# A change to a kernel

A Trainium2 kernel in raw Bass. Each change is traced through the code before it is run; then its result is given, and at the end why.

## The inputs

From the reference program:

~~~python
kernel_name = 'mk_gps_d2_gnn_r8_21a7ee'
~~~

The reference program's inputs, by name, type and shape:

~~~text
x: float32 [1250, 512]
src: int32 [20000]
dst: int32 [20000]
edge_attr_8: float32 [20000, 8]
L0_gnn_ln_g: float32 [512]
L0_gnn_ln_b: float32 [512]
L0_gnn_Wq: float32 [512, 512]
L0_gnn_bq: float32 [512]
L0_gnn_Wk: float32 [512, 512]
L0_gnn_bk: float32 [512]
L0_gnn_Wv: float32 [512, 512]
L0_gnn_bv: float32 [512]
L0_gnn_W1: float32 [512, 512]
L0_gnn_b1: float32 [512]
L0_gnn_W2: float32 [512, 512]
L0_gnn_b2: float32 [512]
L0_mix_Wqkv: float32 [1536, 512]
L0_mix_Wout: float32 [512, 512]
L0_mix_bout: float32 [512]
L0_ffn_Wg: float32 [512, 8]
L0_ffn_bg: float32 [8]
L0_ffn_W1: float32 [8, 512, 256]
L0_ffn_b1: float32 [8, 256]
L0_ffn_W2: float32 [8, 256, 512]
L0_ffn_b2: float32 [8, 512]
L1_gnn_W1l: float32 [512, 512]
L1_gnn_b1l: float32 [512]
L1_gnn_W1r: float32 [512, 512]
L1_gnn_W2l: float32 [512, 512]
L1_gnn_b2l: float32 [512]
L1_gnn_W2r: float32 [512, 512]
L1_gnn_ln1_w: float32 [512]
L1_gnn_ln1_b: float32 [512]
L1_gnn_ln2_w: float32 [512]
L1_gnn_ln2_b: float32 [512]
L1_mix_Wq: float32 [512, 512]
L1_mix_Wk: float32 [512, 512]
L1_mix_Wv: float32 [512, 512]
L1_mix_Wo: float32 [512, 512]
L1_mix_bo: float32 [512]
L1_mix_proj: float32 [266, 64]
L1_ffn_Wg: float32 [512, 16]
L1_ffn_bg: float32 [16]
L1_ffn_We: float32 [16, 512, 512]
L1_ffn_be: float32 [16, 512]
~~~

## The kernel

This version passes the check below. Parts that the changes do not touch are left out, as marked.

~~~python
from collections import namedtuple
from contextlib import ExitStack
import concourse.bass as bass
from concourse import mybir
import numpy as np
P = 128
N = 1250
D = 512
E = 20000
H = 8
HD = D // H
NT = 10
NP = NT * P
LAST = N - (NT - 1) * P
KC = D // P
GRP = [(0, 4), (4, 4), (8, 2)]
CH = [(0, 512), (512, 512), (1024, 256)]
EP = 125
ET = E // EP
ST = 176
TILES = 166
# ... lines 22 to 28 stand in the diff
BLOCKS = (2 * N + EXP0 * (P - 1)) // P
EXP1 = 16
SCALE = float(HD) ** -0.5
BIG = 1.0e30
LN_EPS = 1e-5
F32 = mybir.dt.float32
F32R = mybir.dt.float32r
BF16 = mybir.dt.bfloat16
F16 = mybir.dt.float16
I32 = mybir.dt.int32
# ... lines 39 to 42 left out
def constants():
    i = np.arange(P)
    c = np.zeros((P, 1056 + BITS), np.float32)
# ... lines 46 to 61 left out
    c[:, 1056:1056 + BITS] = 2.0 ** np.arange(BITS)
    return c, np.broadcast_to(np.arange(NP, dtype=np.float16), (P, NP)).copy()
class Build:
    def __init__(self, nc, a, out):
        self.nc, self.a, self.out, self.stage = nc, a, out, 0
        self.where = {}
    def over(self, name, new, shape, dt=F32, words=0):
        return self.nc.alloc_sbuf_tensor_at(f"s{self.stage}_{new}", shape, dt, offset=self.where[name] + 4 * words)
    def tools(self, ctx, sems):
        nc = self.nc
        self.stage = n = self.stage + 1
        def sb(name, shape, dt=F32):
            self.where[name] = -(-nc.sbuf_base // 32) * 32
            return ctx.enter_context(nc.sbuf_tensor(f"s{n}_{name}", shape, dt))
        ps = lambda name, shape, dt=F32: ctx.enter_context(nc.psum_tensor(f"s{n}_{name}", shape, dt))
        self.held = held = []
        ctx.callback(self.clear, held)
        s = namedtuple("Semaphores", sems)(*[self.semaphore(f"{n}_{self.stage}") for n in sems.split()])
        return sb, ps, s
# ... lines 81 to 84 left out
    def semaphore(self, name):
        self.held.append(self.nc.alloc_semaphore(name))
        return self.held[-1]
def chain(eng, sem):
    n = [0]
    def link(ins):
        n[0] += 1
        ins.then_inc(sem, 1)
        eng.wait_ge(sem, n[0])
# ... lines 94 to 129 left out
        last = nc.tensor.transpose(dst[:, t * P:(t + 1) * P], rows[:, t0 + t, c * P:(c + 1) * P], ident)
    fill.done(last)
class Norm:
# ... lines 133 to 135 left out
    def stats(self, link, rows, stats_sem):
# ... lines 137 to 156 left out
class RowNorm:
# ... lines 158 to 160 left out
    def stats(self, dve, link, rows, n):
# ... lines 162 to 177 left out
def row_chunks(w):
    return w.rearrange("(c p) n -> p c n", p=P)
def bcast(v, parts=P):
    return v.rearrange("(a n) -> a n", a=1).broadcast_to([parts, v.shape[0]])
def prepare(b, top):
    nc, a = b.nc, b.a
    psb, _, _ = b.tools(top, "")
    b.cst = psb("cst", [P, 1056 + BITS])
    b.iota_h = psb("iota_h", [P, NP], F16)
    b.starts = psb("starts", [1, 16], I32)
    b.steps = psb("steps", [1, TILES // BITS + 1], I32)
    b.cols = psb("cols", [P, 28])
    b.deg = psb("deg", [P, NT])
    b.few = psb("few", [1, 1], I32)
    b.R0 = psb("R0", [P, NT, D])
    b.xnT = psb("xnT", [P, KC, NP])
    b.rs = psb("rs", [P, NT])
    b.q_dram = nc.dram_tensor("q_dram", (NP, D), F32).ap()
    b.k_dram = nc.dram_tensor("k_dram", (NP, D), F32).ap()
    b.v_dram = nc.dram_tensor("v_dram", (NP, D), F32).ap()
    b.rec_dram = nc.dram_tensor("rec_dram", (P * ST, RW), F32).ap()
# ... lines 199 to 206 stand in the diff
    b.rowid = rowid = psb("rowid", [EP, ET], I32)
    b.ids_i = ids_i = psb("ids_i", [EP, 2, ET], I32)
    with ExitStack() as ctx:
        sb, ps, s = b.tools(ctx, "cst_in iota_in x_in ids_in ew_in gb_in zeroed stats roots root2 scaled xn tp tp_free onehot "
                                "chain_v counted offs_ps based pairs mm mm_free ids rec_ready pad_ready zero_in "
                                "pad_out kv_sb consts lnb")
        w_in = [b.semaphore(f"w_in{i}") for i in range(2)]
        kv_out = [b.semaphore(f"kv_out{i}") for i in range(4)]
        WB = EP + 2 * LO
        oh = sb("oh", [P, ET, HI + LO], BF16)
# ... lines 217 to 222 stand in the diff
        hist_reg = sb("hist", [P, LO * ET], BF16)
        hist = hist_reg[:HI, :].rearrange("p (l t) -> p l t", l=LO)
        lnb = b.over("hist", "lnb", [P, KC, P])
        cum_reg = sb("cum", [P, LO * ET])
        cum = cum_reg[:HI, :].rearrange("p (l t) -> p l t", l=LO)
        w = [sb("w0", [P, KC, D]), cum_reg[:, 0:KC * D].rearrange("p (c n) -> p c n", c=KC)]
# ... lines 229 to 233 left out
        before = sb("before", [EP, EP], BF16)
        picks = [sb(f"pick{i}", [EP, 3, WB]) for i in range(2)]
        hilo = b.over("pick0", "hilo", [EP, 2, ET], I32)
        off = sb("off", [HI, 4])
        off_i = sb("off_i", [HI, 2], I32)
        place_f = sb("place_f", [EP, 12])
        pos = sb("pos", [EP, 3, 12], I32)
        bank = [ps(f"bank{i}", [P, D]) for i in range(8)]
        totals = bank[7]
        FULL = (NT - 1) * P
# ... lines 244 to 249 stand in the diff
        fills_after = lambda g: FILLS[2 * (g - 2):2 * (g - 1)] if g >= 2 else []
        block = ctx.enter_context(nc.Block())
        @block.sync
        def _(sp):
            sp.dma_start(ids_i[:, 0, :], a["src"].rearrange("(p t) -> p t", p=EP)).then_inc(s.ids_in, 16)
            sp.dma_start(cst[:, :], a["c_cst"]).then_inc(s.cst_in, 16)
            sp.dma_start(ids_i[:, 1, :], a["dst"].rearrange("(p t) -> p t", p=EP)).then_inc(s.ids_in, 16)
            sp.dma_start(b.R0[:, 0:NT - 1, :], a["x"][0:FULL].rearrange("(t p) d -> p t d", p=P)).then_inc(s.x_in, 16)
            sp.wait_ge(s.zeroed, 1)
            sp.dma_start(b.R0[0:LAST, NT - 1, :], a["x"][FULL:N]).then_inc(s.x_in, 16)
            sp.dma_start(b.cols[:, :], a["c_cols"]).then_inc(s.gb_in, 16)
            sp.wait_ge(s.pad_ready, 1)
            for j in range(4):
                sp.dma_start(b.rec_dram.rearrange("(p t) w -> p t w", p=P)[:, j * ST // 4:(j + 1) * ST // 4, :],
                             pad[:, :, :]).then_inc(s.pad_out, 16)
            sp.dma_start(rec[:, :, 4:RW], a["edge_attr_8"].rearrange("(p t) h -> p t h", p=EP)).then_inc(s.ew_in, 16)
            sp.dma_start(w[0][:, :, :], row_chunks(a[PROJ[0][0]])).then_inc(w_in[0], 16)
            sp.dma_start(bias[:, 0, :], bcast(a[PROJ[0][1]])).then_inc(w_in[0], 16)
            sp.dma_start(b.iota_h[:, :], a["c_iota"]).then_inc(s.iota_in, 16)
# ... lines 269 to 274 stand in the diff
                    sp.wait_ge(s.kv_sb, n + 1)
                    sp.dma_start(PROJ[i][2][j * P:(j + 1) * P, :], kvs[:, n % 4, :]).then_inc(kv_out[n % 4], 16)
            for i in range(4):
                sp.wait_ge(kv_out[i], 16 * len(range(i, 2 * NT, 4)))
            sp.wait_ge(s.iota_in, 16)
        @block.gpsimd
        def _(pool):
            nc.gpsimd.memset(pad[:, :, :], 0.0).then_inc(s.zero_in, 1)
            pool.wait_ge(s.zero_in, 1)
            nc.gpsimd.memset(ohT[64:HI + LO, :, EP:WB], 0.0).then_inc(s.zero_in, 1)
# ... lines 285 to 289 left out
            pool.wait_ge(s.ew_in, 16)
            pool.wait_ge(s.pad_out, 64)
            for t in range(SORTED_EARLY):
                if t % 12 == 0:
                    pool.wait_ge(s.ids, t // 12 + 1)
                nc.gpsimd.indirect_dma_start(
                    out=b.rec_dram, out_offset=bass.IndirectOffsetOnAxis(ap=rowid[:, t:t + 1], axis=0),
                    in_=rec[:, t, :], in_offset=None).then_inc(b.scattered, 16)
        @block.scalar
        def _(act):
            n = [0]
            def take():
                n[0] += 1
                act.wait_ge(s.tp, n[0])
                return bank[(n[0] - 1) % 4]
            for k in range(HISTS):
                src = take()
                nc.scalar.activation(hist[:, :, 32 * k:32 * k + 32], src[:HI, :].rearrange("p (t l) -> p l t", t=32),
                                     ACT.Copy).then_inc(s.tp_free, 1)
            act.wait_ge(s.stats, 1)
            nc.scalar.activation(ln[:, 0, :], ln[:, 0, :], ACT.Sqrt).then_inc(s.roots, 1)
            for g in range(TURNS):
                src = take()
                nc.scalar.activation(ohT[:, 8 * g:8 * g + 8, 0:EP],
                                     src[:, :].bitcast(BF16)[:HI + LO, :].rearrange("p (t e) -> p t e", t=8)[:, :, 0:EP],
                                     ACT.Copy).then_inc(s.tp_free, 1)
            act.wait_ge(s.stats, 2)
            nc.scalar.activation(ln[:, 3, :], ln[:, 3, :], ACT.Sqrt).then_inc(s.root2, 1)
            act.wait_ge(s.scaled, 1)
            act.wait_ge(s.pad_out, 64)
            for t in range(NT):
                nc.scalar.activation(xn[:, t, :], b.R0[:, t, :], ACT.Identity, scale=ln[:, 1, t:t + 1],
                                     bias=ln[:, 2, t:t + 1]).then_inc(s.xn, 1)
            act.wait_ge(s.gb_in, 16)
            for t0, nt in GRP:
                for c in range(KC):
# ... lines 326 to 328 left out
                    nc.scalar.activation(b.xnT[:, c, cols], src[:, 0:nt * P], ACT.Copy).then_inc(s.tp_free, 1)
        @block.vector
        def _(dve):
            link = chain(dve, s.chain_v)
            v = nc.vector
            v.memset(b.R0[96:P, NT - 1, :], 0.0).then_inc(s.zeroed, 1)
            dve.wait_ge(s.ids_in, 32)
            v.tensor_scalar(hilo[:, 0, :], ids_i[:, 0, :], 4, None, ALU.logical_shift_right)
            link(v.tensor_scalar(hilo[:, 1, :], ids_i[:, 0, :], LO - 1, None, ALU.bitwise_and))
            dve.wait_ge(s.cst_in, 16)
            QT = ET // 4
            for part in range(4):
                t = slice(part * QT, (part + 1) * QT)
                v.tensor_tensor(oh[:EP, t, 0:HI], hilo[:, 0, t].unsqueeze(2).broadcast_to([EP, QT, HI]),
                                cst[:EP, 256:256 + HI].unsqueeze(1).broadcast_to([EP, QT, HI]), ALU.is_equal)
                v.tensor_tensor(oh[:EP, t, HI:], hilo[:, 1, t].unsqueeze(2).broadcast_to([EP, QT, LO]),
                                cst[:EP, 256 + HI:256 + HI + LO].unsqueeze(1).broadcast_to([EP, QT, LO]),
                                ALU.is_equal).then_inc(s.onehot, 1)
            v.tensor_copy(identb[:, :], ident).then_inc(s.consts, 1)
            v.tensor_scalar(before[:, :], cst[:EP, 128:128 + EP], cst[:EP, 603:604], None, ALU.is_lt)
            dve.wait_ge(s.x_in, 32)
            for t in range(NT):
                last = v.bn_stats(st[:, t, :], b.R0[:, t, :])
# ... lines 352 to 355 left out
            v.tensor_scalar_add(ln[:, 0, :], mv[:, :, 1], LN_EPS).then_inc(s.stats, 1)
            dve.wait_ge(s.tp_free, HISTS)
            link(v.tensor_tensor_scan(cum.rearrange("p l t -> p (l t)"), hist.rearrange("p l t -> p (l t)"),
                                      hist.rearrange("p l t -> p (l t)"), 0.0, ALU.add, ALU.max))
            link(v.tensor_copy(off[:, 0:1], cum[:, LO - 1, ET - 1:ET]))
            v.engine_nop().then_inc(s.counted, 1)
            dve.wait_ge(s.roots, 1)
# ... lines 363 to 365 left out
            v.engine_nop().then_inc(s.scaled, 1)
# ... lines 367 to 381 left out
            v.tensor_copy(rec[:, :, 2].bitcast(I32), ids_i[:, 1, :])
            v.tensor_copy(rec[:, :, 3], ids_i[:, 0, :])
            link(v.tensor_scalar(hilo[:, 0, :], ids_i[:, 0, :], P - 1, None, ALU.bitwise_and))
            link(v.tensor_copy(rec[:, :, 0], hilo[:, 0, :]))
            v.engine_nop().then_inc(s.rec_ready, 1)
            n = [0]
            def place(g):
                t0 = 12 * g
                nt = sum(k for _, k in GROUPS[g])
                for t, k in GROUPS[g]:
                    src = bank[4 + n[0] % 4][:EP, 0:k * WB].rearrange("p (t e) -> p t e", t=k)
# ... lines 393 to 395 left out
                    v.scalar_tensor_tensor(out=pick[:, 0:k, 0:EP], in0=src[:, :, 0:EP], scalar=1.5,
                                           in1=before[:, :].unsqueeze(1).broadcast_to([EP, k, EP]), op0=ALU.is_ge, op1=ALU.mult)
                    v.tensor_tensor(pick[:, 0:k, EP:WB].rearrange("p t (i l) -> p t i l", i=2),
                                    src[:, :, EP:WB].rearrange("p t (i l) -> p t i l", i=2),
                                    oh[:EP, t:t + k, HI:].unsqueeze(2).broadcast_to([EP, k, 2, LO]), ALU.mult).then_inc(s.mm_free, 1)
# ... lines 401 to 408 left out
            def project(i, t):
# ... lines 410 to 412 left out
                if t < 0:
                    dve.wait_ge(w_in[i], 32)
# ... lines 415 to 425 left out
            link(v.tensor_tensor(ln[:, 3, :], mv[:, :, 1], ln[:, 1, :], ALU.mult))
            link(v.tensor_tensor(ln[:, 3, :], ln[:, 3, :], ln[:, 1, :], ALU.mult))
            link(v.tensor_scalar_add(ln[:, 3, :], ln[:, 3, :], LN_EPS))
            v.engine_nop().then_inc(s.stats, 1)
            place(1)
            dve.wait_ge(s.gb_in, 16)
            v.tensor_copy(lnb[:, :, :], b.cols[:, KC:2 * KC].unsqueeze(2).broadcast_to([P, KC, P])).then_inc(s.lnb, 1)
            for t in range(NT):
                dve.wait_ge(s.xn, t + 1)
                v.tensor_tensor(b.R0[:, t, :], b.R0[:, t, :], xn[:, t, :], ALU.add)
            dve.wait_ge(s.root2, 1)
            link(v.reciprocal(b.rs[:, :], ln[:, 3, :]))
            for g in range(2, len(GROUPS)):
                place(g)
                for i, t in fills_after(g):
                    project(i, t)
        @block.tensor
        def _(pe):
            n, m = [0], [0]
            def take():
                n[0] += 1
                if n[0] > 4:
                    pe.wait_ge(s.tp_free, n[0] - 4)
# ... lines 449 to 454 left out
            for k in range(HISTS):
                dst = take()
                for i in range(32):
                    t = 32 * k + i
                    if t % (ET // 4) == 0:
                        pe.wait_ge(s.onehot, 1 + t // (ET // 4))
                    last = nc.tensor.matmul(dst[:HI, i * LO:(i + 1) * LO], oh[:EP, t, 0:HI], oh[:EP, t, HI:], start=True, stop=True)
                last.then_inc(s.tp, 1)
            pe.wait_ge(s.consts, 1)
            for g in range(TURNS):
                dst = take()
                for i in range(8):
                    last = nc.tensor.transpose(dst[:, :].bitcast(BF16)[:HI + LO, i * P:i * P + EP], oh[:EP, 8 * g + i, :],
                                               identb[:EP, :EP])
                last.then_inc(s.tp, 1)
# ... lines 470 to 477 left out
            pe.wait_ge(s.tp_free, n[0])
            pe.wait_ge(s.based, 1)
            def places(g):
                for t0, k in GROUPS[g]:
                    dst = fill()
                    for i in range(k):
                        last = nc.tensor.matmul(dst[:EP, i * WB:(i + 1) * WB], ohT[:, t0 + i, 0:EP], ohT[:, t0 + i, :],
# ... lines 485 to 488 left out
            for t0, nt in GRP:
                pe.wait_ge(s.xn, t0 + nt)
                for c in range(KC):
                    dst = take()
                    for t in range(nt):
                        last = nc.tensor.transpose(dst[:, t * P:(t + 1) * P], xn[:, t0 + t, c * P:(c + 1) * P], ident)
                    last.then_inc(s.tp, 1)
            for g in range(2, len(GROUPS)):
                places(g)
                if g == 2:
                    pe.wait_ge(s.lnb, 1)
                    pe.wait_ge(s.tp_free, n[0])
                for i, t in fills_after(g):
                    if t < 0:
                        pe.wait_ge(w_in[i], 32)
                    dst = fill()
                    for c in range(KC):
                        last = nc.tensor.matmul(dst[:, :], lnb[:, c, :] if t < 0 else xgT[:, c, t * P:(t + 1) * P], w[i][:, c, :],
                                                start=(c == 0), stop=(c == KC - 1))
                    last.then_inc(s.mm, 1)
def linear_attention(b, top):
    nc, a, cst = b.nc, b.a, b.cst
    ident = cst[:, 0:128]
# ... lines 512 to 522 stand in the diff
        qT = sb("qT", [P, KC, NP])
        nmax = sb("nmax", [P, KC])
# ... lines 525 to 549 stand in the diff
                sp.dma_start(deg_dram[i].rearrange("(h l) -> h l", l=LB), deg_hl[i * HB:(i + 1) * HB, i * LB:(i + 1) * LB]
                             ).then_inc(s.deg_out, 16)
            sp.wait_ge(s.deg_out, 48)
# ... lines 553 to 560 stand in the diff
        def _(pool):
            for t in range(SORTED_EARLY, ET):
                nc.gpsimd.indirect_dma_start(
                    out=b.rec_dram, out_offset=bass.IndirectOffsetOnAxis(ap=b.rowid[:, t:t + 1], axis=0),
                    in_=b.rec[:, t, :], in_offset=None).then_inc(b.scattered, 16)
            pool.wait_ge(b.scattered, 16 * ET)
        @block.tensor
        def _(pe):
            na, nd = [0], [0]
            def fill_a():
                n = na[0]
                na[0] += 1
                if n >= 4:
                    pe.wait_ge(s.fa_free, n - 3)
                return bank[n % 4]
# ... lines 576 to 581 stand in the diff
                    pe.wait_ge(s.fd_free, n - 3)
                return bank[4 + n % 4]
            def rows(dst, wi, t, sem):
                for c in range(KC):
                    last = nc.tensor.matmul(dst[:, :], b.xnT[:, c, t * P:(t + 1) * P], w[wi][:, c, :], start=(c == 0), stop=(c == KC - 1))
                last.then_inc(sem, 1)
            pe.wait_ge(w_in[1], 16)
            for m in range(KC):
                for c0, cw in CH:
# ... lines 591 to 594 left out
                    last.then_inc(s.fa, 1)
            pe.wait_ge(s.dst_oh, 1)
            for t, k in THREES:
                last = nc.tensor.matmul(bank[7][:k * HB, 0:k * LB], oh_hi[:EP, t * HB:(t + k) * HB],
                                        oh_lo[:EP, t:t + k, :], start=(t == 0), stop=(k < 3), skip_group_check=True)
            last.then_inc(s.dst_ps, 1)
            pe.wait_ge(w_in[0], 16)
            pe.wait_ge(w_in[2], 16)
            for t in range(NT):
                rows(fill_d(), 0, t, s.fd)
                rows(fill_a(), 2, t, s.fa)
            for m in range(KC):
                pe.wait_ge(s.kexp, m + 1)
                for t0, nt in GRP:
                    dst = fill_a()
                    for t in range(nt):
                        last = nc.tensor.transpose(dst[:, t * P:(t + 1) * P], kT[:, m, (t0 + t) * P:(t0 + t + 1) * P], ident)
                    last.then_inc(s.fa, 1)
            for t0, nt in GRP:
                pe.wait_ge(s.qn, t0 + nt)
                for m in range(KC):
# ... lines 616 to 618 left out
                    last.then_inc(s.fa, 1)
            pe.wait_ge(s.v_in, NT)
            pe.wait_ge(s.krow, 3 * KC)
            for m in range(KC):
# ... lines 623 to 626 left out
                last.then_inc(s.fd, 1)
            pe.wait_ge(s.qT_in, 3 * KC)
            for m in range(KC):
                pe.wait_ge(s.ctx_in, m + 1)
                for c0, cw in CH:
                    dst = fill_a()
                    nc.tensor.matmul(dst[:, 0:cw], cx[:, m, :], qT[:, m, c0:c0 + cw], start=True, stop=True).then_inc(s.fa, 1)
# ... lines 634 to 636 left out
        def _(act):
            n = [0]
            def empty(out, shape, sem):
                act.wait_ge(s.fa, n[0] + 1)
# ... lines 641 to 646 left out
            for m in range(KC):
                for c0, cw in CH:
                    empty(kT[:, m, c0:c0 + cw], cw, None)
            for m in range(KC):
                act.wait_ge(s.kmax, m + 1)
                nc.scalar.activation(kT[:, m, 0:N], kT[:, m, 0:N], ACT.Exp, bias=nmax[:, m:m + 1],
# ... lines 653 to 659 left out
            for m in range(KC):
                for t0, nt in GRP:
# ... lines 662 to 664 left out
            for t0, nt in GRP:
# ... lines 666 to 669 left out
            for m in range(KC):
                for c0, cw in CH:
                    empty(b.xnT[:, m, c0:c0 + cw], cw, None)
            act.wait_ge(s.fa_free, n[0])
        @block.vector
        def _(dve):
# ... lines 676 to 684 stand in the diff
            link(nc.vector.tensor_reduce(steps[:, WORDS * BITS:], by_word, AX.X, ALU.add))
            nc.vector.tensor_copy(b.steps[:, :], steps[:, WORDS * BITS:])
            nc.vector.tensor_tensor(oh_hi[:EP, :].rearrange("p (t h) -> p t h", h=HB), hilo[:, 0, :].unsqueeze(2).broadcast_to([EP, ET, HB]),
                                    cst[:EP, 128:128 + HB].unsqueeze(1).broadcast_to([EP, ET, HB]), ALU.is_equal)
            nc.vector.tensor_tensor(oh_lo[:EP, :, :], hilo[:, 1, :].unsqueeze(2).broadcast_to([EP, ET, LB]),
                                    cst[:EP, 128:128 + LB].unsqueeze(1).broadcast_to([EP, ET, LB]),
                                    ALU.is_equal).then_inc(s.dst_oh, 1)
            for m in range(KC):
                dve.wait_ge(s.fa_free, 3 * (m + 1))
                nc.vector.memset(kT[:, m, N:NP], 0.0)
                nc.vector.tensor_reduce(nmax[:, m:m + 1], kT[:, m, 0:N], AX.X, ALU.max, negate=True).then_inc(s.kmax, 1)
            heads = lambda x: x.rearrange("p (h d) -> p h d", h=H)
            each = lambda x: x.unsqueeze(2).broadcast_to([P, H, HD])
# ... lines 698 to 704 left out
            for t in range(NT):
                dve.wait_ge(s.fd, t + 1)
# ... lines 707 to 716 left out
            for m in range(KC):
                dve.wait_ge(s.fd, NT + m + 1)
                nc.vector.scalar_tensor_tensor(out=cx[:, m, :], in0=bank[4 + (NT + m) % 4][:, 0:P], scalar=rsum[:, m:m + 1],
# ... lines 720 to 727 left out
    b.sort.close()
def groups_of(b, pe):
    at = pe.alloc_register()
    pe.reg_mov(at, 0)
    for t in range(TILES):
        if t:
            pe.reg_add(at, at, (b.words[t // BITS] >> (t % BITS)) & 1)
        yield t, pe.snap(at, min_val=0, max_val=NT - 1)
    pe.free_register(at)
def edge_scores(b, top):
    nc, a = b.nc, b.a
    psb, _, _ = b.tools(top, "")
    b.AT = psb("AT", [P, NT, NP], F32R)
    b.AT_dram = nc.dram_tensor("AT_dram", (P, NT, NP), F32).ap()
    b.vals = psb("vals", [P, NT, D])
    b.den = psb("den", [P, NT, 3 * H])
    b.fold = top.enter_context(ExitStack())
    psb, _, _ = b.tools(b.fold, "")
    b.w12 = psb("w12", [P, KC, D])
    b.b12 = psb("b12", [P, D])
    b.mid = top.enter_context(ExitStack())
    psb, _, _ = b.tools(b.mid, "")
    b.recs = psb("recs", [P, ST, RW])
    b.W = psb("W", [P, ST, H])
    b.identb = psb("identb", [P, P], BF16)
    b.w12_in = b.semaphore("w12_in")
    b.w1T, b.w2 = b.over("AT", "w1T", [P, KC, D], F32, KC * NP), b.over("AT", "w2", [P, KC, D], F32, KC * (NP + D))
    with ExitStack() as ctx:
        sb, ps, s = b.tools(ctx, "loaded loaded1 qh ql identb zeroed ids idsT dist away ohT qe prod red wv_in vs vs_free v_sb")
        KB = 8
        arrived = [b.semaphore(f"k_in{i}") for i in range(KB)]
        qh, ql = sb("qh", [P, NT, D], F32R), sb("ql", [P, NT, D], F32R)
        q_rows = b.q_rows
# ... lines 761 to 765 left out
        v_out = [b.semaphore(f"v_out{i}") for i in range(2)]
# ... lines 767 to 779 left out
        def _(sp):
# ... lines 781 to 783 left out
            sp.dma_start(wv[:, :, :], row_chunks(a["L0_gnn_Wv"])).then_inc(s.wv_in, 16)
            sp.dma_start(bv[:, :], bcast(a["L0_gnn_bv"])).then_inc(s.wv_in, 16)
            sp.wait_ge(s.ql, NT)
            sp.dma_start(b.w2[:, :, :], row_chunks(a["L0_gnn_W2"])).then_inc(b.w12_in, 16)
# ... lines 788 to 791 left out
            sp.dma_start(b.w1T[:, :, :], row_chunks(a["L0_gnn_W1T"])).then_inc(b.w12_in, 16)
# ... lines 793 to 806 left out
        def _(act):
# ... lines 808 to 815 left out
            for j in range(NT):
                nc.scalar.activation(qh[:, j, :], q_rows[:, j, :], ACT.Copy).then_inc(s.qh, 1)
            act.wait_ge(s.zeroed, 1)
# ... lines 819 to 824 left out
        def _(dve):
            nc.vector.tensor_copy(b.identb[:, :], cst[:, 0:128]).then_inc(s.identb, 1)
            nc.vector.memset(idsT[1][:, :], 0.0).then_inc(s.zeroed, 1)
            nc.vector.memset(W[:, TILES:ST, :], 0.0)
            for j in range(NT):
                dve.wait_ge(s.qh, j + 1)
                nc.vector.tensor_tensor(ql[:, j, :], q_rows[:, j, :], qh[:, j, :], ALU.subtract).then_inc(s.ql, 1)
# ... lines 832 to 903 left out
def edge_softmax(b, top):
    nc, cst = b.nc, b.cst
    G = ST // 16
    with ExitStack() as ctx:
        sb, ps, s = b.tools(ctx, "c srep_s tpw tps evac ends sel selc carried squared minus back spread tb fin less fw fw_free row1")
# ... lines 909 to 924 left out
        bank = [ps(f"sb{i}", [P, D]) for i in range(8)]
# ... lines 926 to 936 left out
        def _(dve):
            link = chain(dve, s.c)
            v = nc.vector
            v.tensor_copy(srep[:, :, :, :], recs[:, 0:ST, 3].rearrange("p (t g) -> p g t", t=16).unsqueeze(2).broadcast_to([P, G, H, 16])).then_inc(s.srep_s, 1)
# ... lines 941 to 996 left out
        def _(pool):
            nc.gpsimd.tensor_copy(b1[:, :, :], b.cols[:, 8:8 + KC].unsqueeze(2).broadcast_to([P, KC, P])).then_inc(s.row1, 1)
# ... lines 999 to 1064 left out
def edge_sums(b, top):
    nc = b.nc
    with ExitStack() as ctx:
        sb, ps, s = b.tools(ctx, "zeroed made0 made1 oh0 oh1 used ready kept counts rounded stored split cv")
        VB = 8
        arrived = [b.semaphore(f"v_in{i}") for i in range(VB)]
# ... lines 1071 to 1100 left out
        def _(dve):
            link = chain(dve, s.cv)
            nc.vector.memset(zeros[:, :], 0.0).then_inc(s.zeroed, 1)
# ... lines 1104 to 1111 left out
            for t in range(TILES):
# ... lines 1113 to 1119 left out
                nc.vector.tensor_scalar(ohf[i][:, :], b.cst[:, 128:256], recs[:, t, 0:1], None, ALU.is_equal).then_inc(oh_s[i], 1)
                dve.wait_ge(arrived[t % VB], 16 * (t // VB + 1))
                nc.vector.tensor_tensor(vw[i][:, :].rearrange("p (h d) -> p h d", h=H),
                                        vbuf[t % VB][:, :].rearrange("p (h d) -> p h d", h=H),
                                        W[:, t, :].unsqueeze(2).broadcast_to([P, H, HD]), ALU.mult).then_inc(made[i], 1)
# ... lines 1125 to 1138 left out
        def _(act):
# ... lines 1140 to 1143 left out
            act.wait_ge(s.zeroed, 1)
# ... lines 1145 to 1169 left out
def expert_in(sp, b, e):
    sp.dma_start(b.wall[:, e, 0:2 * D].rearrange("p (c n) -> p c n", c=KC), row_chunks(b.a["L0_ffn_W1"][e])).then_inc(b.wall_in, 16)
    sp.dma_start(b.wall[:, e, 2 * D:4 * D].rearrange("p (c n) -> p c n", c=2), row_chunks(b.a["L0_ffn_W2"][e])).then_inc(b.wall_in, 16)
# ... lines 1173 to 1175 left out
def block_in(nc, b, k, out, x_in):
    nc.gpsimd.indirect_dma_start(out=out, out_offset=None, in_=b.x_rows,
                                 in_offset=bass.IndirectOffsetOnAxis(ap=b.rows[:, k:k + 1], axis=0)).then_inc(x_in[k % 4], 16)
def attention_out(b, top):
# ... lines 1180 to 1182 left out
    psb, _, _ = b.tools(b.route, "")
# ... lines 1184 to 1188 left out
    b.wall_in = b.semaphore("wall_in")
    with ExitStack() as ctx:
        sb, ps, s = b.tools(ctx, "fa fa_free fd fd_free fv fv_half fv_free lg lg_free pf pf_free b_in listed routed g_in normed biased stats sd scaled xf cv cp "
                                "consts expd shifted sums hot inv rows stored kept w12h w12l woh wol wo_used mixh mixl vTl")
        EARLY = 4
        wo_in = [b.semaphore(f"wo_in{c}") for c in range(KC)]
# ... lines 1195 to 1229 left out
        bank = [ps(f"bank{i}", [P, D]) for i in range(8)]
        _, _, z = b.tools(ctx, "xt xts hid hb gel ht hts sec ysb wl_in")
        XB, YB = 4, 3
        x_in = [b.semaphore(f"x_in{i}") for i in range(XB)]
        y_out = [b.semaphore(f"y_out{i}") for i in range(YB)]
        over = lambda name, shape, words: b.over("xnT", name, shape, F32, words)
# ... lines 1236 to 1244 left out
        vals, R0, mixT = b.vals, b.R0, b.xnT
# ... lines 1246 to 1249 left out
        def _(sp):
# ... lines 1251 to 1254 left out
            sp.dma_start(wg[:, :, :], row_chunks(a["L0_ffn_Wg"])).then_inc(s.g_in, 16)
# ... lines 1256 to 1260 left out
            for t in range(NT):
                if t == NT - 1:
                    sp.wait_ge(s.fd, NT)
# ... lines 1264 to 1267 left out
            for k in range(BLOCKS):
                sp.wait_ge(z.ysb, k + 1)
                sp.dma_start(y_slots[k * P:(k + 1) * P, :], y[k % YB][:, :]).then_inc(y_out[k % YB], 16)
                if k == 2:
                    sp.wait_ge(s.routed, 1)
                    sp.dma_start(b.wl[:, :, :], row_chunks(a["L1_gnn_W1lT"])).then_inc(z.wl_in, 16)
# ... lines 1274 to 1279 left out
        def _(pool):
# ... lines 1281 to 1291 left out
            def biased(t):
                nc.gpsimd.tensor_tensor(R0[:, t, :], R0[:, t, :], bias[:, 0, :], ALU.add).then_inc(s.biased, 1)
# ... lines 1294 to 1307 left out
        def _(dve):
# ... lines 1309 to 1311 left out
            def weigh(t):
                v.tensor_tensor(vals[:, t, :].rearrange("p (h d) -> p h d", h=H), vals[:, t, :].rearrange("p (h d) -> p h d", h=H),
                                rden[:, t, :].unsqueeze(2).broadcast_to([P, H, HD]), ALU.mult).then_inc(s.normed, 1)
# ... lines 1315 to 1330 left out
            def low(t):
                src = turned_v.take()
                if t >= 2:
                    dve.wait_ge(s.fd, t - 1)
# ... lines 1335 to 1429 left out
            v.tensor_tensor(in_block[:, :, :], wide(hi[:, 1, :], 2 * NT, NB), iota[:, 0:NB].unsqueeze(1).broadcast_to([P, 2 * NT, NB]),
                            ALU.is_equal).then_inc(s.hot, 1)
# ... lines 1432 to 1479 left out
        def _(act):
            turned_v = Emptier(act, bank[0:2], s.fv, s.fv_half)
            full = Emptier(act, bank[2:3], s.fa, s.fa_free)
            def high(t):
                src = turned_v.take()
                if t >= 2:
                    act.wait_ge(s.fd, t - 1)
# ... lines 1487 to 1494 left out
            for t in range(NT + 1):
                if t:
                    norm.apply(act, vals[:, t - 1, :], R0[:, t - 1, :], t - 1).then_inc(s.xf, 1)
# ... lines 1498 to 1532 left out
        def _(pe):
            fv = Filler(pe, bank[0:2], s.fv, s.fv_free)
            fa = Filler(pe, bank[2:3], s.fa, s.fa_free)
            fd = Filler(pe, bank[3:5], s.fd, s.fd_free)
# ... lines 1537 to 1597 left out
            def turn_x(k):
                pe.wait_ge(x_in[k % XB], 16 * (k // XB + 1))
# ... lines 1600 to 1645 left out
def sage(b, top):
    nc, a, cst = b.nc, b.a, b.cst
    ident = cst[:, 0:128]
    with ExitStack() as ctx:
        sb, ps, s = b.tools(ctx, "fa fa_free fy fy_half fy_free fd fd_free stats sd scaled xn z_in hn hw hb h1 cv  "
                                "mid at_in w_in b_in lnv_in x3a wv_in wk_in whi wll wrl xf xlo x_out xh xl wvh wvl wkh wkl fv fv_free b2_in c24 cbt cbs b_hi b_st bb bbs acc")
        sb("w_reg", [P, 5 * D])
# ... lines 1653 to 1662 left out
        xT_in = [b.semaphore(f"xT_in{i}") for i in range(len(CH))]
# ... lines 1664 to 1666 left out
        bank = [ps(f"bank{i}", [P, D]) for i in range(8)]
        R0, xn, xnT, AT = b.R0, b.vals, b.xnT, b.AT
        GB = 4
        g_in = [b.semaphore(f"g_in{i}") for i in range(GB)]
# ... lines 1671 to 1694 left out
        def _(sp):
# ... lines 1696 to 1700 left out
            for i in range(2):
                if i:
# ... lines 1703 to 1706 left out
                    sp.dma_start(wl[:, :, :], row_chunks(a["L1_gnn_W2lT"])).then_inc(s.w_in, 16)
                    for c in range(KC):
                        sp.dma_start(wr[c], a["L1_gnn_W2rT"][c * P:(c + 1) * P, :]).then_inc(s.w_in, 16)
# ... lines 1710 to 1716 left out
            sp.wait_ge(s.fd, 3 * NT)
            sp.dma_start(wv[:, :, :], row_chunks(a["L1_mix_Wv"])).then_inc(s.wv_in, 16)
# ... lines 1719 to 1722 left out
            sp.wait_ge(s.fd, 4 * NT)
            sp.dma_start(wk[:, :, :], row_chunks(a["L1_mix_Wk"])).then_inc(s.wk_in, 16)
        @block.tensor
        def _(pe):
            fa = Filler(pe, bank[:2], s.fa, s.fa_free)
            fy = Filler(pe, bank[2:4], s.fy, s.fy_free)
            fd = Filler(pe, bank[4:6], s.fd, s.fd_free)
# ... lines 1730 to 1745 left out
            def turn(layer, t):
                pe.wait_ge((s.xn, s.h1)[layer], t + 1)
# ... lines 1748 to 1798 left out
        def _(act):
            fa = Emptier(act, bank[:2], s.fa, s.fa_free)
# ... lines 1801 to 1804 left out
            def h_in(t):
# ... lines 1806 to 1809 left out
                act.wait_ge(s.fd, 2 * NT + t - 1 if t >= 2 else NT)
# ... lines 1811 to 1822 left out
            for t in range(NT + 2):
                if t < NT:
                    norm.root(act, t)
                    norm.apply(act, xn[:, t, :], R0[:, t, :], t).then_inc(s.xn, 1)
# ... lines 1827 to 1829 left out
            for layer, rows in ((0, h), (1, xn)):
# ... lines 1831 to 1837 left out
                for t in range(NT + 1):
# ... lines 1839 to 1842 left out
                    if layer == 0 and 2 <= t < 2 + KC:
                        act.wait_ge(s.w_in, 16 * (KC + 1))
# ... lines 1845 to 1867 left out
        def _(dve):
# ... lines 1869 to 1871 left out
            fd = Emptier(dve, bank[4:6], s.fd, s.fd_free)
# ... lines 1873 to 1882 left out
            def h_low(t):
                dve.wait_ge(s.fa_free, NT + t + 1)
                if t >= 2:
                    dve.wait_ge(s.fd, 2 * NT + t - 1)
                v.tensor_tensor(xlo[t % 2][:, :, :], xf[:, :, :], xhi[t % 2][:, :, :], ALU.subtract).then_inc(s.xlo, 1)
            def y_low_and_z(layer, t):
# ... lines 1889 to 1894 left out
                dve.wait_ge(s.fd_free, fd.n)
                dve.sem_inc(s.z_in, 1)
            def expert_sums(t):
# ... lines 1898 to 1906 left out
                v.tensor_tensor(R0[:, t, :], R0[:, t, :], bank[6 + t % 2][:, :], ALU.add).then_inc(s.bbs, 1)
# ... lines 1908 to 1952 left out
        def _(pool):
# ... lines 1954 to 1974 left out
            for t in range(NT):
                pool.wait_ge(s.h1, t + 1)
                nc.gpsimd.tensor_tensor(R0[:, t, :], R0[:, t, :], h[:, t, :], ALU.add).then_inc(s.mid, 1)
            pool.wait_ge(s.lnv_in, 64)
            for t in range(NT + 1):
                if t < NT:
                    biased(1, t)
                if t:
                    pool.wait_ge(s.hb, NT + t)
                    pool.wait_ge(s.mid, t)
                    nc.gpsimd.tensor_tensor(R0[:, t - 1, :], R0[:, t - 1, :], xn[:, t - 1, :], ALU.add).then_inc(s.x3a, 1)
def performer(b, top):
# ... lines 1987 to 1991 left out
    with ExitStack() as ctx:
        sb, ps, s = b.tools(ctx, "w_in whs wls p_in p_zero ones_in bo biased cv "
# ... lines 1994 to 2009 left out
        cx = b.over("v_reg", "cx", [P, 36, HD])
# ... lines 2011 to 2026 left out
        we_in = [b.semaphore(f"we_in{c}") for c in range(KC)]
# ... lines 2028 to 2036 left out
        bank = [ps(f"bank{i}", [P, D]) for i in range(8)]
        R0 = b.R0
# ... lines 2039 to 2042 left out
        def _(sp):
# ... lines 2044 to 2047 left out
            for i in range(2):
                if i:
                    sp.wait_ge(s.wls, i)
                sp.dma_start(wst[:, :, :], row_chunks(a[W[i]])).then_inc(s.w_in, 16)
                if i == 0:
                    sp.dma_start(bo[:, :], bcast(a["L1_mix_bo"])).then_inc(s.bo, 16)
                    sp.dma_start(wg[:, :, :], row_chunks(a["L1_ffn_Wg"])).then_inc(s.g_in, 16)
# ... lines 2055 to 2067 left out
        def _(pool):
            g = nc.gpsimd
            g.memset(pj[:, :, :], 0.0).then_inc(s.p_zero, 1)
            def split(i):
                pool.wait_ge(s.w_in, 16 * (i + 1))
# ... lines 2073 to 2076 left out
            for t in range(NT):
                g.tensor_tensor(R0[:, t, :], R0[:, t, :], bo[:, :], ALU.add).then_inc(s.biased, 1)
            pool.wait_ge(s.used, 2 * NT)
            split(0)
            for k, (t0, nt, h) in enumerate(GH):
                for t in range(nt):
                    if t == 0:
                        pool.wait_ge(s.rden, k + 1)
                    g.tensor_scalar(eq[k % 3][:, t, :], eq[k % 3][:, t, :], EPS, rd[:, t0 + t, h:h + 1], ALU.add,
                                    ALU.mult).then_inc(s.scaled, 1)
# ... lines 2087 to 2095 left out
        def _(pe):
# ... lines 2097 to 2183 left out
            for k in range(len(GH) + 3):
# ... lines 2185 to 2196 left out
                if 2 <= k < len(GH) + 2:
                    t0, nt, h = GH[k - 2]
                    nq += nt
                    pe.wait_ge(s.scaled, nq)
# ... lines 2201 to 2237 left out
        def _(act):
# ... lines 2239 to 2295 left out
            for t in range(NT + 3):
                if t < NT:
                    norm.root(act, t)
                if 1 <= t <= NT:
                    norm.apply(act, xf[:, t - 1, :], R0[:, t - 1, :], t - 1).then_inc(s.xf, 1)
# ... lines 2301 to 2455 left out
~~~

## The check

Each version is built for the chip and then run in the instruction-level simulator with its race detector on. The run must end, and the outputs must be finite and agree with the reference within bounds. A version can fail by a data race, a semaphore race, a deadlock, NaN or inf, wrong values, a read of memory that it has not written, or a refusal by the build. The simulator fills memory that was never written with NaN and refuses most reads of bytes that still belong to an earlier tile. The race detector takes semaphore waits and drains, with what follows from them, as order. Queue order serves between TensorE's matmuls and transposes, except in the row-tile case below; on another engine it does not order a compute instruction's write after an earlier compute instruction's read, whatever the distance. It also counts as data races, when nothing orders them, two engines on one PSUM bank and 32-partition quadrant, reads included; two matmuls from different row tiles of one tiling mode into one bank and quadrant; and two Pool instructions in which different Q7 cores both read or both write the same 16 partitions, the cores being counted from each operand's start partition. A wait on an engine's compute instruction covers its earlier compute instructions. Most reads of SBUF or PSUM bytes last written under another tensor's name are refused, padding included.

## Change 1, to the kernel above

~~~diff
--- before.py
+++ after.py
@@ -22,7 +22,7 @@
 BITS = 24
 RW = 12
 HI, LO = 80, 16
-SORTED_EARLY = 76
+SORTED_EARLY = 78
 M = 266
 MC = [(0, 128), (128, 128), (256, 10)]
 EXP0, HID0 = 8, 256
@@ -199,8 +199,8 @@
     cst = b.cst
     ident = cst[:, 0:128]
     b.sort = top.enter_context(ExitStack())
-    psb, _, so = b.tools(b.sort, "scattered")
-    b.scattered = so.scattered
+    psb, _, so = b.tools(b.sort, "scattered mixk_in")
+    b.scattered, b.mixk_in = so.scattered, so.mixk_in
     psb("xg_reg", [P, KC * NP])
     b.xgT = xgT = b.over("xg_reg", "xgT", [P, KC, NP])
     b.rec = rec = psb("rec", [EP, ET, RW])
@@ -217,6 +217,8 @@
         xn_reg = sb("xn_rows", [P, NT * D])
         xn = xn_reg[:, :].rearrange("p (t d) -> p t d", t=NT)
         kvs = xn_reg[:, 0:4 * D].rearrange("p (j d) -> p j d", j=4)
+        mixk = b.over("xn_rows", "mixk", [P, KC, D], F32, 4 * D)
+        b.mixk_at = b.where["xn_rows"] + 4 * 4 * D
         pad = b.over("xn_rows", "pad", [P, ST // 4, RW])
         ohT = sb("ohT", [HI + LO, ET, WB], BF16)
         base = [ohT[:HI, :, EP + i * LO:EP + (i + 1) * LO] for i in range(2)]
@@ -244,6 +246,7 @@
         PROJ = [("L0_gnn_Wk", "L0_gnn_bk", b.k_dram), ("L0_gnn_Wq", "L0_gnn_bq", b.q_dram)]
         MAGIC = 1.5 * 2.0 ** 23 * 256
         HISTS, TURNS = ET // 32, ET // 8
+        XN_READ = HISTS + TURNS + KC * len(GRP)
         THREES = [(t, min(3, ET - t)) for t in range(0, ET, 3)]
         GROUPS = [THREES[k:k + 4] for k in range(0, len(THREES), 4)]
         FILLS = [(i, t) for i in range(2) for t in range(-1, NT)]
@@ -269,6 +272,8 @@
             sp.wait_ge(s.based, 1)
             sp.dma_start(w[1][:, :, :], row_chunks(a[PROJ[1][0]])).then_inc(w_in[1], 16)
             sp.dma_start(bias[:, 1, :], bcast(a[PROJ[1][1]])).then_inc(w_in[1], 16)
+            sp.wait_ge(s.tp_free, XN_READ)
+            sp.dma_start(mixk[:, :, :], row_chunks(a["L0_mix_WqkvT"])[:, :, D:2 * D]).then_inc(b.mixk_in, 16)
             for i in range(2):
                 for j in range(NT):
                     n = i * NT + j
@@ -512,11 +517,13 @@
     with ExitStack() as ctx:
         sb, ps, s = b.tools(ctx, "fa fa_free fd fd_free kmax kexp qsub qexp qn v_in krow qT_in ctx_in cv ca "
                                 "dst_oh dst_ps dst_sb deg_out deg_in degmax q_in")
-        w_in = [b.semaphore(f"mw_in{i}") for i in range(3)]
+        w_in = [b.semaphore("mw_in0"), b.mixk_in, b.semaphore("mw_in2")]
+        kT = sb("kT", [P, KC, NP])
+        cx = sb("cx", [P, KC, P])
         sb("w_reg", [P, 3 * KC * D])
-        w = [b.over("w_reg", f"w{i}", [P, KC, D], F32, i * KC * D) for i in range(3)]
-        b.q_rows = b.over("w_reg", "q_rows", [P, NT, D])
-        kT = sb("kT", [P, KC, NP])
+        w = [b.over("w_reg", f"w{i}", [P, KC, D], F32, k * KC * D) for i, k in ((0, 0), (1, 2), (2, 1))]
+        assert b.where["w_reg"] + 4 * 2 * KC * D == b.mixk_at
+        b.q_rows = b.over("kT", "q_rows", [P, NT, D])
         q = sb("q", [P, NT, D])
         v = sb("v", [P, NT, D])
         krow = sb("krow", [P, NT, D])
@@ -525,25 +532,24 @@
         ksum = sb("ksum", [P, KC])
         rsum = sb("rsum", [P, KC])
         hm = sb("hm", [P, NT, 3, H])
-        cx = sb("cx", [P, KC, P])
         HB, LB = 40, 32
         oh_hi = b.over("krow", "dst_hi", [P, ET * HB], BF16)
         oh_lo = b.over("krow", "dst_lo", [P, ET, LB], BF16, ET * HB // 2)
-        hilo = sb("hilo", [EP, 2, ET], I32)
         deg_hl = sb("deg_hl", [3 * HB, 3 * LB])
         deg3 = sb("deg3", [P, 3, NT])
         degm = sb("degm", [P, 2])
         WORDS = TILES // BITS + 1
-        begin = sb("begin", [1, NT - 1])
         step = b.over("q", "step", [1, WORDS * BITS, NT - 1])
         steps = sb("steps_f", [1, WORDS * BITS + WORDS])
         deg_dram = nc.dram_tensor("deg_dram", (3, NP), F32).ap()
         THREES = [(t, min(3, ET - t)) for t in range(0, ET, 3)]
         bank = [ps(f"bank{i}", [P, D]) for i in range(8)]
+        hilo = bank[6][:EP, 0:2 * ET].bitcast(I32).rearrange("p (i t) -> p i t", i=2)
+        begin = bank[6][0:1, 2 * ET:2 * ET + NT - 1]
         block = ctx.enter_context(nc.Block())
         @block.sync
         def _(sp):
-            for i in (1, 0, 2):
+            for i in (0, 2):
                 sp.dma_start(w[i][:, :, :], row_chunks(a["L0_mix_WqkvT"])[:, :, i * D:(i + 1) * D]).then_inc(w_in[i], 16)
             sp.wait_ge(s.dst_sb, 1)
             for i in range(3):
@@ -553,8 +559,7 @@
             with nc.allow_non_contiguous_dma("node degrees, one word each"):
                 for i in range(3):
                     sp.dma_start(deg3[:, i, :], deg_dram[i].rearrange("(t p) -> p t", p=P)).then_inc(s.deg_in, 16)
-            sp.wait_ge(s.fd, NT)
-            sp.wait_ge(s.fa, 3 * KC + NT)
+            sp.wait_ge(s.fa, 3 * KC + NT + 3 * KC)
             sp.dma_start(b.q_rows[:, :, :], b.q_dram.rearrange("(t p) d -> p t d", p=P)).then_inc(s.q_in, 16)
             sp.wait_ge(s.q_in, 16)
         @block.gpsimd
@@ -576,6 +581,8 @@
             def fill_d():
                 n = nd[0]
                 nd[0] += 1
+                if n == 2:
+                    pe.wait_ge(s.dst_oh, 1)
                 if n == 3:
                     pe.wait_ge(s.dst_sb, 1)
                 if n >= 4:
@@ -676,9 +683,9 @@
             link = chain(dve, s.cv)
             nc.vector.tensor_scalar(hilo[:, 0, :], b.ids_i[:, 1, :], 5, None, ALU.logical_shift_right)
             link(nc.vector.tensor_scalar(hilo[:, 1, :], b.ids_i[:, 1, :], LB - 1, None, ALU.bitwise_and))
-            link(nc.vector.tensor_copy(begin[:, :], b.starts[0:1, 1:NT]))
+            link(nc.vector.tensor_copy(begin, b.starts[0:1, 1:NT]))
             link(nc.vector.tensor_tensor(step[:, :, :], b.iota_h[0:1, 0:WORDS * BITS].unsqueeze(2).broadcast_to([1, WORDS * BITS, NT - 1]),
-                                         begin[:, :].unsqueeze(1).broadcast_to([1, WORDS * BITS, NT - 1]), ALU.is_equal))
+                                         begin.unsqueeze(1).broadcast_to([1, WORDS * BITS, NT - 1]), ALU.is_equal))
             link(nc.vector.tensor_reduce(steps[:, 0:WORDS * BITS], step[:, :, :], AX.X, ALU.add))
             by_word = steps[:, 0:WORDS * BITS].rearrange("p (w i) -> p w i", w=WORDS)
             link(nc.vector.tensor_tensor(by_word, by_word, cst[0:1, 1056:1056 + BITS].unsqueeze(1).broadcast_to([1, WORDS, BITS]), ALU.mult))
~~~

### Trace

Step 1, the hunks.
- SORTED_EARLY goes from 76 to 78: two scatters move from the Pool loop of linear_attention to that of prepare.
- b.sort gains the semaphore mixk_in.
- mixk is laid over xn_rows from word 4*D, and mixk_at records its address.
- XN_READ is added.
- SP gets a wait on s.tp_free and a DMA of the K weights into mixk.
- In linear_attention, w_in[1] becomes b.mixk_in. kT and cx move in front of w_reg, w1 and w2 swap thirds, an assert is added, and q_rows goes over kT.
- hilo and begin move into bank[6].
- SP no longer loads w[1], and its wait before q_rows changes.
- fill_d gains a wait on dst_oh at n == 2.
- begin is used as a view.

Step 2, the scatters. t = 76 and 77 fall under the wait taken at t = 72, s.ids >= 7, which covers group 6 (t = 72..83). The second loop runs from 78 to 159, so the total stays at 160 scatters and `16 * ET` still holds. pool.wait_ge(s.ew_in, 16) and s.pad_out >= 64 precede both. This closes.

Step 3, addresses. Counting in words from the stage base, oh takes 160*96*2 bytes = 30720 bytes = 7680 words. xn_rows starts at 7680 and mixk at 7680+2048 = 9728, running to 11775. In linear_attention kT takes 5120 and cx 512, so w_reg starts at 5632. Its third number 2 starts at 5632+4096 = 9728. The assert holds if oh is the first allocation of its stage, as printed. No earlier tensor of the next stage lies on mixk. w0 takes third 0 and w2 third 1, so neither DMA touches it.

Step 4, who uses words 2048..4095 of xn_rows in prepare? xn is [P, NT, D], so those words are tiles t = 4, 5, 6, 7. kvs is words 0..2047 and pad is words 0..527, so neither meets mixk. The users of the tiles are:
- the ACT writes `nc.scalar.activation(xn[:, t, :], ...)`;
- the PE transposes of `xn[:, t0 + t, ...]`;
- the DVE adds `v.tensor_tensor(b.R0[:, t, :], b.R0[:, t, :], xn[:, t, :], ALU.add)`.

Step 5, does `sp.wait_ge(s.tp_free, XN_READ)` cover the first two? HISTS = 5, TURNS = 20 and KC*len(GRP) = 12, so XN_READ = 37. ACT increments tp_free 5 + 20 + 12 times on the printed lines. Increment 37 comes from the copy of the last transpose, which waited for s.tp 37. ACT's writes stand before that on its queue, and PE's transposes complete in order. Both are covered.

Step 6, does it cover the DVE adds? The add for t = 4 waits s.xn >= 5 and carries no then_inc; the same goes for t = 5, 6, 7. DVE reaches the adds after place(1), the gb_in wait and the lnb copy.
The PE transposes wait for s.xn >= 4, 8 and 10 and for tp_free n-4. Of DVE's work they can depend only on what precedes them. With four placement banks (4 to 7) and groups 0 and 1 giving fills 0..7, mm_free can be asked for at most in the range of places 0 and 1, all before the adds.
ACT's copies wait on gb_in and s.tp. Thus tp_free can reach 37 while DVE is still inside place(1) or at the add of t = 0.

Step 7, is there another path from the adds to SP? DVE's next increments after the adds are reciprocal's on chain_v, which only DVE waits for, then mm_free of place(2), ids and kv_sb. place(2) needs PE's places(2), issued after all transposes. SP waits on kv_sb only in the loop below the new DMA. s.based and zeroed are earlier. Lines 326-328 are unseen and sit inside ACT's copy loop; the printed names there (src, cols, take) are what they must supply. Nothing printed orders the adds.
So the DMA's write of tiles 4..7 and DVE's reads of xn[:, 4..7] are unordered. In values, a DMA landing first would add W_k rows into R0. The old code put nothing of SP's on these bytes; kvs is written by DVE itself after the linked reciprocal.

Step 8, reading w[1] in linear_attention. The bytes were last written through the tensor "mixk" of the prepare stage. PE reads w[1] through a new tensor named "w1", made by b.over at the same address. SP's loop `for i in (0, 2)` no longer writes w[1]. The check refuses most reads of bytes last written under another tensor's name, so this read is open to refusal. It occurs one stage later than step 7. The semaphore itself is sound: pe.wait_ge(w_in[1], 16) is b.mixk_in with one DMA of 16, and b.sort holds it until linear_attention's end.

Step 9, bank[6]. hilo uses columns 0..319 as I32, begin columns 320..328, within 512. The writes are 4-byte dtypes from VectorE, which the Trainium skill's PSUM page allows. Each tensor_tensor has one PSUM input: hilo against cst in SBUF, begin against iota_h in SBUF. The first PE use of bank 6 is fill_d n = 2, after s.dst_oh; dst_oh's increment is on DVE's last hilo reader, and begin's reader is earlier and linked. THREES use bank 7. Closed by `if n == 2: pe.wait_ge(s.dst_oh, 1)`.

Step 10, q_rows over kT. The new wait is fa >= 12 + 10 + 12 = 34. fa counts 12 kT chunks, 10 v rows and 12 transposes of kT, so the last PE reader of kT is done. ACT's exps are before it through kexp, and the DVE max and memset before those. q_rows keeps the base address it had, since kT now stands first. Closed by `sp.wait_ge(s.fa, 3 * KC + NT + 3 * KC)`.

Step 11, weighing. Two findings remain. The missing order between DVE's xn adds and the mixk DMA lies in the first stage and exists on every schedule, because the detector goes by waits and not by timing. The renamed read of w[1] comes later. The forecast is a data race on xn_rows, tiles 4 to 7, with a refused read of w1 as the next candidate.

Verdict before the run: it fails with a data race (chance of passing: 5 in 100).

### Result

The version failed with a data race.

~~~text
RaceCondition: Single-core race (core 0)
WRITE(s3_mixk_50) without proper synchronization with prior op READ(s3_xn_rows) which is DVE instruction #97, but this WRITE is only synchronized with DVE instructions through #75. The current op is SDMA packets on HWDGE queue of SP (qSPDynamicHW) engines 0,1,2,3,4,5,6,7,8,9,10,11,12,13,14,15 (#16 on engine 0).
Prior Instruction I-632 : DVE TensorTensor wait:S[xn_3]>=5 out=[dt.float32@s1_R0_set+2048:[[5120, 128], [1, 512]]] in=[dt.float32@s1_R0_set+2048:[[5120, 128], [1, 512]], dt.float32@s3_xn_rows_set+2048:[[5120, 128], [1, 512]]] op=AluOpType.add 
Current Instruction I-77 :  SP DMACopy wait:S[tp_free_3]>=37 out=[dt.float32@s3_mixk_50_set:[[2048, 128], [512, 4], [1, 512]]] in=[dt.float32@in_L0_mix_WqkvT_set+512:[[1536, 128], [196608, 4], [1, 512]]] queue=qSPDynamicHW mode=Copy oob_is_err=True cce_op=AluOpType.bypass single_packet=False ant_dge_precooked=True  update:S[mixk_in_2]+=16
~~~

## Trying a fix

Steps 6 and 7 found this: DVE #97 is the add for t = 4 (`xn_3` >= 5), beyond the covered #75; of the users of `xn`, `tp_free_3` >= 37 orders only ACT's and PE's. SP needs a count on the adds. Step 8's renamed read of `w[1]` needs the `mixk` tensor itself.

~~~diff
--- before.py
+++ after.py
@@ -210,5 +210,5 @@
         sb, ps, s = b.tools(ctx, "cst_in iota_in x_in ids_in ew_in gb_in zeroed stats roots root2 scaled xn tp tp_free onehot "
                                 "chain_v counted offs_ps based pairs mm mm_free ids rec_ready pad_ready zero_in "
-                                "pad_out kv_sb consts lnb")
+                                "pad_out kv_sb consts lnb added")
         w_in = [b.semaphore(f"w_in{i}") for i in range(2)]
         kv_out = [b.semaphore(f"kv_out{i}") for i in range(4)]
@@ -218,5 +218,5 @@
         xn = xn_reg[:, :].rearrange("p (t d) -> p t d", t=NT)
         kvs = xn_reg[:, 0:4 * D].rearrange("p (j d) -> p j d", j=4)
-        mixk = b.over("xn_rows", "mixk", [P, KC, D], F32, 4 * D)
+        b.mixk = mixk = b.over("xn_rows", "mixk", [P, KC, D], F32, 4 * D)
         b.mixk_at = b.where["xn_rows"] + 4 * 4 * D
         pad = b.over("xn_rows", "pad", [P, ST // 4, RW])
@@ -274,4 +274,5 @@
             sp.dma_start(bias[:, 1, :], bcast(a[PROJ[1][1]])).then_inc(w_in[1], 16)
             sp.wait_ge(s.tp_free, XN_READ)
+            sp.wait_ge(s.added, NT)
             sp.dma_start(mixk[:, :, :], row_chunks(a["L0_mix_WqkvT"])[:, :, D:2 * D]).then_inc(b.mixk_in, 16)
             for i in range(2):
@@ -438,5 +439,5 @@
             for t in range(NT):
                 dve.wait_ge(s.xn, t + 1)
-                v.tensor_tensor(b.R0[:, t, :], b.R0[:, t, :], xn[:, t, :], ALU.add)
+                v.tensor_tensor(b.R0[:, t, :], b.R0[:, t, :], xn[:, t, :], ALU.add).then_inc(s.added, 1)
             dve.wait_ge(s.root2, 1)
             link(v.reciprocal(b.rs[:, :], ln[:, 3, :]))
@@ -522,5 +523,5 @@
         cx = sb("cx", [P, KC, P])
         sb("w_reg", [P, 3 * KC * D])
-        w = [b.over("w_reg", f"w{i}", [P, KC, D], F32, k * KC * D) for i, k in ((0, 0), (1, 2), (2, 1))]
+        w = [b.over("w_reg", "w0", [P, KC, D]), b.mixk, b.over("w_reg", "w2", [P, KC, D], F32, KC * D)]
         assert b.where["w_reg"] + 4 * 2 * KC * D == b.mixk_at
         b.q_rows = b.over("kT", "q_rows", [P, NT, D])
~~~

Ten adds give `s.added` its count of 10, so the DMA follows every DVE read of `xn`. None of the adds needs a later SP instruction, so no new deadlock is visible. PE then reads the K weights under the name they were written with, as `b.q_rows` is already carried across stages. Remaining risks are one more semaphore, left-out users of the `mixk` bytes, and the untested bank 6 and `kT` overlays. Chance of passing: 80 in 100.

The patched version passed the check.

The run confirms the patch as a whole; the patched version was not run on a chip. Counting the adds cures the race and keeps the early load of the K weights. `sp.wait_ge(s.added, NT)` asks slightly more than the bytes need: `mixk` covers tiles 4 to 7, so 8 would do, and the adds of t = 8 and 9 may no longer overlap the DMA. The `b.mixk` hunk was not tested alone.

## Why change 1 failed

The check takes semaphore waits and drains, with what follows from them, as order, and a wait on an engine's compute instruction covers its earlier compute instructions. A count that ACT raises says nothing of a DVE read from which nothing leads to it.

Before the change no DMA of SP wrote these bytes in this stage. `kvs` lies on other tiles and is likely written by DVE itself, behind the adds.

The Trainium skill's architecture overview agrees: engines run in parallel and synchronize only through semaphores. A chip is therefore exposed too: if the DMA lands first, K weights are added into `R0`. How often DVE lags that far was not run.

The trace in hindsight. Steps 6 and 7 decided it, and they hold: the adds carry no increment, and nothing printed leads from them to SP ahead of the new DMA. Recounted: 7680 + 2048 = 9728, 5632 + 4096 = 9728, pad 44 * 12 = 528, fa 12 + 10 + 12 = 34, begin in columns 320 to 328.

Step 7 leaned on left-out lines 326-328, and step 6's fills on left-out 485-488; the message settles the missing order. Step 8's second fault, reading `w1` where `mixk` wrote, was never shown by a run. The patched version does not have it, since `b.mixk` is now the operand itself. Steps 9 and 10 are consistent with the pass.

To carry over. When a prefetch DMA is laid over a buffer in use, list every engine that reads or writes those bytes and find, for each engine's compute instructions, an increment on a compute instruction or a drain, at or after the last use of those bytes, which the DMA's queue waits for, directly or through other waits. A count taken from one consumer's chain (here the transposes) covers another consumer only where that chain itself waited for the other's last use.
